# Last layer: residual added on the tensor engine in PSUM, statistics and normalisation read straight from the banks, and the row evacuation of the earlier layers swapped between the vector and scalar engines

A Trainium2 kernel in raw Bass, reviewed for correctness before it was run.

## The reference

~~~python
import numpy as np
import jax
import jax.numpy as jnp
def _softmax(x, axis=-1):
    return jax.nn.softmax(x, axis=axis)
def _gelu(x):
    return jax.nn.gelu(x, approximate=True)
def _silu(x):
    return jax.nn.silu(x)
def _sigmoid(x):
    return jax.nn.sigmoid(x)
def _layernorm(x, axis=-1, eps=1e-05):
    m = jnp.mean(x, axis=axis, keepdims=True)
    v = jnp.var(x, axis=axis, keepdims=True)
    return (x - m) / jnp.sqrt(v + eps)
def _scatter_add(tgt, idx, src, axis=0):
    return tgt.at[idx].add(src)
def _segment_sum(src, seg, n):
    return jax.ops.segment_sum(src, seg, n)
kernel_name = 'mk_gnn_resnorm_d1_gnn_r8_773186'
def setup_inputs(seed: int=0):
    np.random.seed(seed)
    _w = jnp.asarray
    def _rec_inputs():
        import jax
        import jax.numpy as jnp
        _gk = jax.random.key(seed)
        x = -0.000202 + 1 * jax.random.normal(jax.random.fold_in(_gk, 1), (6250, 128), jnp.float32)
        _s = jax.random.randint(jax.random.fold_in(_gk, 2), (50000,), 0, 6250, jnp.int32)
        _d = jax.random.randint(jax.random.fold_in(_gk, 3), (50000,), 0, 6250, jnp.int32)
        _loop = jnp.arange(6250, dtype=jnp.int32)
        src = jnp.concatenate([_s, _d, _loop])
        dst = jnp.concatenate([_d, _s, _loop])
        _o = jnp.argsort(dst, stable=True)
        src = src[_o]
        dst = dst[_o]
        edge_type_8 = jax.random.randint(jax.random.fold_in(_gk, 12), (106250,), 0, 8, jnp.int32)
        return (x, src, dst, edge_type_8)
    x, src, dst, edge_type_8 = _rec_inputs()
    def _L0_gnn_setup():
        import jax, jax.numpy as jnp
        import numpy as np
        N = 6250
        E = 200000
        D = 128
        R = 8
        L = 3
        def _rgcn_layer(x, src, dst, edge_type, W, W_root, b):
            n = x.shape[0]
            out = x @ W_root + b
            x_src = x[src]
            for r in range(R):
                mask = (edge_type == r).astype(x.dtype)
                agg = jax.ops.segment_sum(x_src * mask[:, None], dst, num_segments=n)
                cnt = jax.ops.segment_sum(mask, dst, num_segments=n)
                mean = agg / jnp.maximum(cnt, 1.0)[:, None]
                out = out + mean @ W[r]
            return out
        key = jax.random.key(seed)
        ks = jax.random.split(key, 6)
        x = jax.random.normal(ks[0], (N, D), dtype=jnp.float32)
        edge_index = jax.random.randint(ks[1], (2, E), 0, N)
        edge_type = jax.random.randint(ks[2], (E,), 0, R)
        scale = 1.0 / np.sqrt(D)
        Ws = jax.random.normal(ks[3], (L, R, D, D), dtype=jnp.float32) * scale
        W_roots = jax.random.normal(ks[4], (L, D, D), dtype=jnp.float32) * scale
        bs = jnp.zeros((L, D), dtype=jnp.float32)
        return {'x': x, 'edge_index': edge_index, 'edge_type': edge_type, 'Ws': Ws, 'W_roots': W_roots, 'bs': bs}
    _L0_gnn_all = _L0_gnn_setup()
    _L0_gnn_in = {k: v for k, v in _L0_gnn_all.items() if k in ('Ws', 'W_roots', 'bs')}
    del _L0_gnn_all
    return {'x': x, 'src': src, 'dst': dst, 'edge_type_8': edge_type_8, 'L0_gnn_Ws': _L0_gnn_in['Ws'], 'L0_gnn_W_roots': _L0_gnn_in['W_roots'], 'L0_gnn_bs': _L0_gnn_in['bs']}
def reference(x, src, dst, edge_type_8, L0_gnn_Ws, L0_gnn_W_roots, L0_gnn_bs):
    import jax
    import jax.numpy as jnp
    def _L0_gnn_ref(x, edge_index, edge_type, Ws, W_roots, bs):
        import jax, jax.numpy as jnp
        import numpy as np
        N = 6250
        E = 200000
        D = 128
        R = 8
        L = 3
        def _rgcn_layer(x, src, dst, edge_type, W, W_root, b):
            n = x.shape[0]
            out = x @ W_root + b
            x_src = x[src]
            for r in range(R):
                mask = (edge_type == r).astype(x.dtype)
                agg = jax.ops.segment_sum(x_src * mask[:, None], dst, num_segments=n)
                cnt = jax.ops.segment_sum(mask, dst, num_segments=n)
                mean = agg / jnp.maximum(cnt, 1.0)[:, None]
                out = out + mean @ W[r]
            return out
        src, dst = (edge_index[0], edge_index[1])
        h = x
        for i in range(L):
            h = _rgcn_layer(h, src, dst, edge_type, Ws[i], W_roots[i], bs[i])
            if i < L - 1:
                h = jax.nn.relu(h)
        return h
    edge_index = jnp.stack([src, dst])
    x = _layernorm(x + _L0_gnn_ref(x, edge_index, edge_type_8, L0_gnn_Ws, L0_gnn_W_roots, L0_gnn_bs), axis=-1)
    return x
_drawn_inputs = setup_inputs
def setup_inputs(seed=0):
    import zlib
    import numpy as np
    out = dict(_drawn_inputs(seed))
    spreads = {'L0_gnn_bs': (0.0, 0.1)}
    factors = {}
    for name, (base, spread) in spreads.items():
        noise = np.random.default_rng([zlib.crc32(name.encode()), seed]).standard_normal(out[name].shape)
        drawn = base * np.exp(spread * noise) if base else spread * noise
        out[name] = jnp.asarray(drawn.astype(out[name].dtype))
    for name, factor in factors.items():
        out[name] = (out[name] * factor).astype(out[name].dtype)
    return out
~~~

## The kernel before

This version passed the check below.

Parts that the change does not touch are left out, as marked.

~~~python
from contextlib import ExitStack
import concourse.bass as bass
from concourse import mybir
F32 = mybir.dt.float32
BF16 = mybir.dt.bfloat16
I32 = mybir.dt.int32
ALU = mybir.AluOpType
ACT = mybir.ActivationFunctionType
AX = mybir.AxisListType
N = 6250
E = 106250
D = 128
R = 8
L = 3
P = 128
EPS = 1e-5
RAW = -(-E // (P * P))
FULL = E // (P * P)
TAIL = (E - FULL * P * P) // P
REST = E - FULL * P * P - TAIL * P
CT = 16
GT = 4
G = 26
LOOKS = [0, 4, 8, 13, 17, 21, 26]
AHEAD = G // 2
PAIR = 2 * GT
NU = -(-E // (P * CT))
UNITS = 4
NU += -NU % UNITS
NT = NU * CT
assert NT % (G * GT) == 0
NL = NT // (G * GT)
WIN = 16
KEYS = R * WIN
BN = 8
CELLS = BN * R
BUCKETS = -(-N // BN)
NEAR = WIN // BN + 1
BWIN = 32
PARTS = 3
NO_TYPE = 2000
BLK = 512
NB = -(-N // BLK)
NS = -(-N // P)
TB = BLK // P
BANKS = 6
PER = NU // UNITS // NB
NTAIL = N - (NS - 1) * P
NPAD = N + WIN
BPAD = BUCKETS + BWIN
def rgcn(nc, x, src, dst, typ, Ws, Wr, bs, out, table):
    with ExitStack() as ctx:
        def sb(name, shape, dt):
            return ctx.enter_context(nc.sbuf_tensor(name, shape, dt))
        def sem(name):
            return ctx.enter_context(nc.semaphore(name))
# ... lines 57 to 103 left out
        with ExitStack() as early:
            def sb_early(name, shape, dt):
                return early.enter_context(nc.sbuf_tensor(name, shape, dt))
# ... lines 107 to 116 left out
        f_src, f_dst, f_typ, f_bkt, f_cell = (
            slots[:, G * GT - (n + 1) * RAW:G * GT - n * RAW, :] for n in range(5))
        x_rows = out_t[:, :].rearrange("p (t d) -> p t d", d=D)
        x_again = h_t[:, 0:NS * P].rearrange("p (t d) -> p t d", d=D)
        w_rel = sb("w_rel", [D, R, D], F32)
        w_root = sb("w_root", [D, D], F32)
        bias = sb("bias", [D, 1], F32)
        stats = sb("stats", [P, NS, 6], F32)
        moments = sb("moments", [P, NB * TB, 2], F32)
        std = sb("std", [P, NB * TB], F32)
        rstd = sb("rstd", [P, NB * TB], F32)
        shift = sb("shift", [P, NB * TB], F32)
        ps_a = [ctx.enter_context(nc.psum_tensor(f"ps_a{i}", [P, BLK], F32)) for i in range(2)]
        ps_o = [ctx.enter_context(nc.psum_tensor(f"ps_o{i}", [P, BLK], F32)) for i in range(2)]
        ps_r = [ctx.enter_context(nc.psum_tensor(f"ps_r{i}", [P, BLK], F32)) for i in range(2)]
        ps_c = ps_a + ps_o
        ps_w = [ctx.enter_context(nc.psum_tensor(f"ps_w{i}", [P, BLK], F32)) for i in range(2)]
        dst_in = sem("dst_in")
        typ_in = sem("typ_in")
        src_in = sem("src_in")
        x_in = sem("x_in")
        w_in = sem("w_in")
        table_in = sem("table_in")
# ... lines 140 to 170 left out
        root_added = sem("root_added")
        sums_ready = [sem(f"sums_ready_{e}") for e in ("pe", "act")]
        rows_full = pair("rows_full")
        table_ready = sem("table_ready")
        idx_full = [sem(f"idx_full{q}") for q in range(G)]
        gathered = [sem(f"gathered{q}") for q in range(G)]
        block_full = [sem(f"block_full{i}") for i in range(BANKS)]
        block_free = [sem(f"block_free{i}") for i in range(BANKS)]
        oh_full = pair("oh_full")
        oh_free = pair("oh_free")
        a_full = pair("a_full")
        a_free = sem("a_free")
        sums_full = pair("sums_full")
        sums_free = pair("sums_free")
        added = sem("added")
        o_full = pair("o_full")
        o_free = pair("o_free")
        r_full_act = pair("r_full_act")
        r_full_dve = pair("r_full_dve")
        r_free = pair("r_free")
        h_free = sem("h_free")
        residual_in = sem("residual_in")
        stats_in = sem("stats_in")
        var_ready = sem("var_ready")
        std_ready = sem("std_ready")
        rstd_ready = sem("rstd_ready")
        shift_ready = sem("shift_ready")
        out_full = sem("out_full")
        def take(eng, credit):
            eng.wait_ge(credit, 1)
            eng.sem_inc(credit, -1)
        def load_value(eng, ap, lo, hi, why):
            _, v = nc.values_load_multi_w_load_instructions(
                ap, engines=[eng.engine], min_val=lo, max_val=hi, skip_runtime_bounds_check_because=why)
            return v
        def load_passes(eng):
            return load_value(eng, passes[0:1, 0:1], 1, BUCKETS + 1, "a span of nodes over the window")[0]
        def load_bases(eng, start, n):
            return load_value(eng, base_k[0:1, bass.ds(start, n)], 0, N, "the chip clamps them to N")
        def load_buckets(eng, start, n):
            return load_value(eng, bucket_k[0:1, bass.ds(start, n)], 0, BUCKETS,
                              "the chip clamps them to the number of buckets")
        def block_cols(n):
            return min(BLK, N - n * BLK)
        def tile_rows(n):
            return min(P, N - n * P)
        def blocks_of(n):
            return range(n * TB, min((n + 1) * TB, NS))
        banks = ps_r + ps_a + ps_o
        block = ctx.enter_context(nc.Block())
        @block.sync
        def _(sp):
            cut = FULL * P * P
            sp.wait_ge(raw_cleared, 3)
            for raw, flat, landed in ((raw_dst, dst, dst_in), (raw_src, src, src_in), (raw_typ, typ, typ_in)):
                sp.dma_start(raw[:, 0:FULL, :], flat[0:cut].rearrange("(b p e) -> p b e", p=P, e=P))\
                  .then_inc(landed, 16)
                sp.dma_start(raw[0:TAIL, FULL, :],
                             flat[cut:cut + TAIL * P].rearrange("(p e) -> p e", e=P))\
                  .then_inc(landed, 16)
                sp.dma_start(raw[TAIL:TAIL + 1, FULL, 0:REST],
                             flat[E - REST:E].rearrange("(p e) -> p e", p=1)).then_inc(landed, 16)
                if raw is raw_dst:
                    sp.dma_start(raw[TAIL:TAIL + 1, FULL, REST:P],
                                 flat[E - (P - REST):E].rearrange("(p e) -> p e", p=1)).then_inc(landed, 16)
                    for tile in range(TAIL + 1, NT - FULL * P):
                        sp.dma_start(raw[tile:tile + 1, FULL, :],
                                     flat[E - P:E].rearrange("(p e) -> p e", p=1)).then_inc(landed, 16)
            whole = (NS - 1) * P
            sp.dma_start(x_rows[:, 0:NS - 1, :], x[0:whole, :].rearrange("(t p) d -> p t d", p=P))\
              .then_inc(x_in, 16)
            sp.dma_start(x_rows[0:NTAIL, NS - 1, :], x[whole:N, :]).then_inc(x_in, 16)
            def load_weights(layer, landed):
                sp.dma_start(w_rel[:, :, :], Ws[bass.ds(layer, 1), :, :, :].rearrange("l r k d -> k (l r) d"))\
                  .then_inc(w_in, 16)
                sp.dma_start(w_root[:, :], Wr[bass.ds(layer, 1), :, :].rearrange("l k d -> (l k) d"))\
                  .then_inc(w_in, 16)
                sp.dma_start(bias[:, :], bs[bass.ds(layer, 1), :].rearrange("l d -> d l"))\
                  .then_inc(w_in, 16)
                sp.wait_ge(w_in, landed)
                sp.sem_inc(w_ready, 1)
            load_weights(0, 48)
            with sp.Fori(1, L) as layer:
                for n in range(NB):
                    take(sp, rows_full[n % 2])
                    lo, cols = n * BLK, block_cols(n)
                    if cols == BLK:
                        sp.dma_start(table[lo:lo + BLK, :].rearrange("(t p) d -> p t d", p=P),
                                     rows[:, n * TB:(n + 1) * TB, :]).then_inc(table_in, 16)
                    else:
                        sp.dma_start(table[lo:N, :], rows[0:cols, n * TB, :]).then_inc(table_in, 16)
                sp.wait_ge(table_in, layer * (16 * NB))
                sp.sem_inc(table_ready, 1)
                take(sp, w_used)
                load_weights(layer, layer * 48 + 48)
            take(sp, h_free)
            sp.dma_start(x_again[:, 0:NS - 1, :], x[0:whole, :].rearrange("(t p) d -> p t d", p=P))\
              .then_inc(x_in, 16)
            sp.dma_start(x_again[0:NTAIL, NS - 1, :], x[whole:N, :]).then_inc(x_in, 16)
            for n in range(NB):
                take(sp, out_full)
                lo, cols = n * BLK, block_cols(n)
                if cols == BLK:
                    sp.dma_start(out[lo:lo + BLK, :].rearrange("(t p) d -> p t d", p=P),
                                 rows[:, n * TB:(n + 1) * TB, :]).then_inc(out_in, 16)
                else:
                    sp.dma_start(out[lo:N, :], rows[0:cols, n * TB, :]).then_inc(out_in, 16)
            sp.wait_ge(out_in, 16 * NB)
        @block.gpsimd
        def _(pool):
            nc.gpsimd.memset(raw_typ[:, FULL, :], NO_TYPE).then_inc(raw_cleared, 1)
            nc.gpsimd.memset(raw_dst[:, FULL, :], 0).then_inc(raw_cleared, 1)
            nc.gpsimd.memset(raw_src[:, FULL, :], 0).then_inc(raw_cleared, 1)
            nc.gpsimd.memset(ident[:, :], 0.0).then_inc(const_step, 1)
            nc.gpsimd.memset(eps[:, :], EPS).then_inc(const_ready, 1)
            nc.gpsimd.memset(zeros[:, :], 0.0)
            nc.gpsimd.memset(ones[:, :], 1.0)
            nc.gpsimd.memset(inverse[:, :], 0.0)
            nc.gpsimd.memset(count_k[:, :], 0)
            nc.gpsimd.iota(iota_i[:, :], pattern=[[1, P]], base=0, channel_multiplier=0).then_inc(const_ready, 1)
            pool.wait_ge(const_step, 1)
            nc.gpsimd.affine_select(out=ident[:, :], in_=ident[:, :], compare_op=ALU.not_equal, fill=1.0,
                                    base=0, pattern=[[-1, P]], channel_multiplier=1).then_inc(const_ready, 1)
            def gather_ring(source):
# ... lines 295 to 313 left out
        def _(dve):
            def done(ins):
                ins.then_inc(dve_step, 1)
                dve.wait_ge(dve_step, 1)
                dve.sem_inc(dve_step, -1)
            dve.wait_ge(const_ready, 3)
            nc.vector.tensor_scalar(iota_1[:, :], iota_i[:, :], 1.0, None, ALU.add)
            nc.vector.tensor_copy(iota_bf[:, :, :], iota_i[:, 0:CELLS].unsqueeze(2).broadcast_to([P, CELLS, CT]))
            nc.vector.tensor_copy(ident_bf[:, :], ident[:, :])
            dve.wait_ge(dst_in, 16 * (4 + NT - FULL * P - TAIL - 1))
            nc.vector.tensor_reduce(low_i[:, :], raw_dst[:, :, :], AX.X, ALU.min)
# ... lines 325 to 339 left out
            done(nc.vector.scalar_tensor_tensor(f_cell[:, :, :], node_i[:, :, :], float(R), raw_typ[:, :, :],
                                                ALU.mult, ALU.add))
            dve.sem_inc(bkt_ready, 1)
            for b in range(2):
# ... lines 344 to 387 left out
            def add_counts(start, h):
                take(dve, unit_free[h])
                take(dve, counted)
                here = inverse[:, bass.ds(start, BWIN)]
                nc.vector.tensor_tensor(here, here, ps_c[h][0:CELLS, 0:BWIN], ALU.add).then_inc(counted, 1)
            take(dve, bkt_rows_ready)
            for b in range(2):
# ... lines 395 to 436 left out
            def next_windows():
# ... lines 438 to 440 left out
                done(nc.vector.tensor_scalar(rel_k[:, :], rel_k[:, :], float(WIN), None, ALU.subtract))
            def which_bucket(start, tiles):
                nc.vector.tensor_tensor(
                    oh_bkt[:, 0:tiles, :],
                    brel_k[:, bass.ds(start, tiles)].unsqueeze(2).broadcast_to([P, tiles, NEAR]),
                    iota_bf[:, 0:NEAR, 0].unsqueeze(1).broadcast_to([P, tiles, NEAR]), ALU.is_equal)\
                    .then_inc(weights_step, 1)
            def pick(r, tiles):
                take(dve, weights_full[r])
                take(dve, weights_step)
                nc.vector.tensor_tensor(
# ... lines 452 to 454 left out
                    .then_inc(weights_step, 1)
            def add_parts(start, r, tiles):
                take(dve, weights_step)
                dve.sem_inc(weights_free[r], 1)
                nc.vector.tensor_reduce(weight[:, bass.ds(start, tiles)],
                                        picked[:, 0:tiles, :, :].rearrange("p c w k -> p c (w k)"),
                                        AX.X, ALU.add).then_inc(weights_step, 1)
            def keys():
                done(nc.vector.tensor_tensor(key[:, :], typ_t[:, 0:NT], rel_k[:, :], ALU.add))
# ... lines 464 to 466 left out
            def weigh(first, q, t):
                b, col = q % 2, first + (q * GT + t)
                ins = nc.vector.tensor_scalar(
                    onehot[:, b, t, :], iota_1[:, :], key[:, bass.ds(col, 1)],
                    weight[:, bass.ds(col, 1)], ALU.is_equal, ALU.mult)
                if t + 1 == GT:
                    ins.then_inc(oh_full[b], 1)
            def refill(first, q):
                take(dve, oh_free[q % 2])
                nc.vector.tensor_copy(idx[:, q, :], src_t[:, bass.ds(first + (G + q) * GT, GT)])\
                  .then_inc(idx_full[q], 1)
            def add_out(start, q, t):
                b, at = q // 2 % 2, (q % 2 * GT + t) * WIN
                here = out_t[:, bass.ds(start[t], WIN)]
                take(dve, added)
                nc.vector.tensor_tensor(here, here, ps_o[b][:, at:at + WIN], ALU.add).then_inc(added, 1)
            def slot(first, q):
                looks = q in LOOKS[:-1]
                if looks:
                    u = LOOKS.index(q) - 2
                    r, lo = u % 2, LOOKS[u % (len(LOOKS) - 1)]
                    tiles = (LOOKS[u % (len(LOOKS) - 1) + 1] - lo) * GT
                    at = first + ((lo if u >= 0 else lo - G) + AHEAD) * GT
                if q < G:
                    refill(first, q)
                    cells(first + AHEAD * GT, q)
                if looks:
                    which_bucket(at, tiles)
                if q >= 2:
                    start = load_bases(dve, first + (q - 2) * GT, GT)
# ... lines 497 to 499 left out
                for t in range(GT):
# ... lines 501 to 504 left out
                    if looks and t == 0:
                        pick(r, tiles)
                    if looks and t == 2:
                        add_parts(at, r, tiles)
                if looks:
                    take(dve, weights_step)
# ... lines 511 to 524 left out
                            take(dve, weights_step)
                    take(dve, root_added)
                    with dve.Fori(0, NL) as it:
                        first = it * (G * GT)
                        for q in range(2):
                            for t in range(GT):
                                weigh(first, q, t)
                        for q in range(G + 2):
                            slot(first, q)
                    dve.wait_ge(added, 1)
                    for s in sums_ready:
                        dve.sem_inc(s, 1)
                    for r in range(2):
                        take(dve, weights_full[r])
                        dve.sem_inc(weights_free[r], 1)
                    take(dve, windows_free)
                    next_windows()
            dve.sem_inc(added, 1)
            take(dve, first_ready)
            with dve.Fori(0, L - 1):
                layer_sums()
                for n in range(0, NB, 2):
                    take(dve, block_full[n % BANKS])
                    part, tiles = tile_rows(n * TB), len(blocks_of(n))
                    done(nc.vector.tensor_scalar(
                        rows[0:part, n * TB:n * TB + tiles, :],
                        banks[n % BANKS][0:part, 0:tiles * D].rearrange("p (t d) -> p t d", d=D),
                        0.0, None, ALU.max))
                    dve.sem_inc(rows_full[0], 1)
                    dve.sem_inc(block_free[n % BANKS], 1)
                first_windows()
            layer_sums()
            def add_residual(n):
                b, part, tiles = n % BANKS, tile_rows(n * TB), len(blocks_of(n))
                take(dve, block_full[b])
                nc.vector.tensor_tensor(
                    rows[0:part, n * TB:n * TB + tiles, :], x_again[0:part, n * TB:n * TB + tiles, :],
                    banks[b][0:part, 0:tiles * D].rearrange("p (t d) -> p t d", d=D), ALU.add)\
                    .then_inc(residual_in, 1)
            def take_stats(n):
                dve.wait_ge(residual_in, n + 1)
                dve.sem_inc(block_free[n % BANKS], 1)
                for s in blocks_of(n):
                    part = tile_rows(s)
                    ins = nc.vector.bn_stats(stats[0:part, s, :], rows[0:part, s, :])
                ins.then_inc(stats_in, 1)
            def take_moments(n):
                dve.wait_ge(stats_in, n + 1)
                for s in blocks_of(n):
                    part = tile_rows(s)
                    ins = nc.vector.bn_aggr(moments[0:part, s, :], stats[0:part, s, :])
                ins.then_inc(var_ready, 1)
            def invert(n):
                dve.wait_ge(std_ready, n + 1)
                part, lo, hi = tile_rows(n * TB), n * TB, n * TB + len(blocks_of(n))
                nc.vector.reciprocal(rstd[0:part, lo:hi], std[0:part, lo:hi]).then_inc(rstd_ready, 1)
                dve.wait_ge(rstd_ready, n + 1)
                nc.vector.scalar_tensor_tensor(shift[0:part, lo:hi], moments[0:part, lo:hi, 0], -1.0,
                                               rstd[0:part, lo:hi], ALU.mult, ALU.mult)\
                    .then_inc(shift_ready, 1)
            dve.wait_ge(x_in, 64)
            for n in range(NB + 3):
                if n < NB:
                    add_residual(n)
                if 0 <= n - 1 < NB:
                    take_stats(n - 1)
                if 0 <= n - 2 < NB:
                    take_moments(n - 2)
                if 0 <= n - 3:
                    invert(n - 3)
        @block.scalar
        def _(act):
            def done(ins):
                ins.then_inc(act_step, 1)
                act.wait_ge(act_step, 1)
                act.sem_inc(act_step, -1)
            act.sem_inc(a_free, 1)
            act.wait_ge(const_ready, 3)
            nc.scalar.activation(std[:, 0:1], eps[:, :], ACT.Sqrt)
            def to_columns(to):
                for b in range(2):
                    lo, hi = b * BLK, min((b + 1) * BLK, RAW * P)
                    take(act, r_full_act[b])
                    done(nc.scalar.copy(to[:, lo:hi], ps_r[b][:, 0:hi - lo]))
                    act.sem_inc(r_free[b], 1)
            act.wait_ge(src_in, 16 * 3)
            done(nc.scalar.copy(f_src[:, :, :], raw_src[:, :, :]))
            act.sem_inc(src_ready, 1)
            to_columns(src_t)
            early = G - -(-5 * RAW // GT)
            for q in range(early):
                nc.scalar.copy(idx[:, q, :], src_t[:, q * GT:(q + 1) * GT]).then_inc(idx_full[q], 1)
            act.wait_ge(typ_in, 16 * 3)
            done(nc.scalar.activation(f_typ[:, :, :], raw_typ[:, :, :], ACT.Copy, bias=1.0, scale=float(WIN)))
            act.sem_inc(typ_ready, 1)
            to_columns(rel_t)
# ... lines 621 to 626 left out
            def root_block(n, b):
                cols = block_cols(n)
                take(act, r_full_act[b])
                done(nc.scalar.activation(out_t[:, n * BLK:n * BLK + cols], ps_r[b][:, 0:cols],
                                          ACT.Identity, bias=bias[:, 0:1]))
                act.sem_inc(r_free[b], 1)
            def clear_pad():
                done(nc.scalar.activation(out_t[:, N:NPAD], ident[:, 0:WIN], ACT.Copy, scale=0.0))
            nc.scalar.copy(src_t[:, NT:NT + G * GT], src_t[:, 0:G * GT])
            take(act, base_ready)
# ... lines 637 to 640 left out
            act.sem_inc(first_ready, 1)
            for n in range(NB):
                b, cols = n % 2, block_cols(n)
                take(act, r_full_act[b])
                done(nc.scalar.copy(h_t[:, n * BLK:n * BLK + cols], ps_r[b][:, 0:cols]))
                act.sem_inc(r_free[b], 1)
            for n in range(NB):
                root_block(n, n % 2)
            clear_pad()
            take(act, passes_ready[1])
            count_of = load_passes(act)
            def turned(q, bank):
                b = q % 2
                take(act, r_full_act[b])
                act.sem_inc(cell_free[b], 1)
                take(act, turned_free[b])
                nc.scalar.copy(oh_cell_t[:, b, :], bank[0:CELLS, :]).then_inc(turned_full[b], 1)
            def evacuate(q):
                a, b, at = q % 2, q // 2 % 2, q % 2 * GT
                take(act, a_full[a])
                act.sem_inc(oh_free[a], 1)
                if q % 2 == 0:
                    take(act, sums_free[b])
                nc.scalar.copy(sums[:, b, :, at:at + GT, :].rearrange("p r t w -> p t r w"),
                               ps_a[a][:, :].rearrange("p (t r w) -> p t r w", r=R, t=GT))\
                  .then_inc(a_free if q % 2 == 0 else sums_full[b], 1)
            def layer_sums():
                with act.Fori(0, count_of):
                    act.sem_inc(root_added, 1)
                    for q in range(AHEAD):
                        turned(q + 1, banks[q % 4])
                    with act.Fori(0, NL):
                        evacuate(0)
                        for q in range(G):
                            if q + 1 < G:
                                evacuate(q + 1)
                            if q >= 1:
                                turned(q - 1, ps_r[(q - 1) % 2])
                        turned(G - 1, ps_r[1])
                    take(act, sums_ready[1])
            with act.Fori(0, L - 1):
                layer_sums()
                for n in range(1, NB, 2):
                    take(act, block_full[n % BANKS])
                    part, tiles = tile_rows(n * TB), len(blocks_of(n))
                    done(nc.scalar.activation(
                        rows[0:part, n * TB:n * TB + tiles, :],
                        banks[n % BANKS][0:part, 0:tiles * D].rearrange("p (t d) -> p t d", d=D), ACT.Relu))
                    act.sem_inc(rows_full[1], 1)
                    act.sem_inc(block_free[n % BANKS], 1)
                done(nc.scalar.activation(h_t[:, 0:N], out_t[:, 0:N], ACT.Relu))
                act.sem_inc(h_ready, 1)
                for n in range(NB):
                    root_block(n, n % 2)
                clear_pad()
            act.sem_inc(h_free, 1)
            layer_sums()
            for n in range(NB + 1):
                if n < NB:
                    part, lo, hi = tile_rows(n * TB), n * TB, n * TB + len(blocks_of(n))
                    act.wait_ge(var_ready, n + 1)
                    nc.scalar.activation(std[0:part, lo:hi], moments[0:part, lo:hi, 1], ACT.Sqrt,
                                         bias=eps[0:part, 0:1]).then_inc(std_ready, 1)
                if n > 0:
                    act.wait_ge(shift_ready, n)
                    for s in blocks_of(n - 1):
                        part = tile_rows(s)
                        ins = nc.scalar.activation(rows[0:part, s, :], rows[0:part, s, :], ACT.Identity,
                                                   bias=shift[0:part, s:s + 1], scale=rstd[0:part, s:s + 1])
                    ins.then_inc(out_full, 1)
        @block.tensor
        def _(pe):
            for b in range(2):
                pe.sem_inc(r_free[b], 1)
                pe.sem_inc(sums_free[b], 1)
                pe.sem_inc(o_free[b], 1)
                pe.sem_inc(turned_free[b], 1)
                pe.sem_inc(cell_free[b], 1)
                pe.sem_inc(weights_free[b], 1)
            pe.wait_ge(const_ready, 3)
            def to_columns(raw):
                for b in range(2):
                    take(pe, r_free[b])
                    for n in range(b * TB, min((b + 1) * TB, RAW)):
                        ins = nc.tensor.transpose(ps_r[b][:, (n - b * TB) * P:(n - b * TB + 1) * P],
                                                  raw[:, n, :], ident[:, :])
                    ins.then_inc(r_full_act[b], 1)
            take(pe, src_ready)
            to_columns(f_src)
            take(pe, low_ready)
            for b in range(2):
                take(pe, r_free[b])
                for n in range(b * TB, min((b + 1) * TB, RAW)):
                    ins = nc.tensor.matmul(ps_r[b][0:1, (n - b * TB) * P:(n - b * TB + 1) * P],
                                           low[:, n:n + 1], ident[:, :], start=True, stop=True)
                ins.then_inc(r_full_dve[b], 1)
            take(pe, rel_ready)
            to_columns(f_dst)
# ... lines 739 to 742 left out
            take(pe, r_free[0])
            nc.tensor.matmul(ps_r[0][0:1, 0:P], most_span[:, :], ident[:, :], start=True, stop=True)\
                .then_inc(r_full_dve[0], 1)
            for b in range(2):
                lo, hi = b * BLK, min((b + 1) * BLK, NT)
                take(pe, r_free[b])
                nc.tensor.matmul(ps_r[b][:, 0:hi - lo], ones[:, :], over_f[:, lo:hi], start=True, stop=True)\
                    .then_inc(r_full_dve[b], 1)
            take(pe, typ_ready)
# ... lines 752 to 755 left out
            def give_r():
                for b in range(2):
                    pe.sem_inc(r_free[b], 1)
            def send_blocks(transpose):
                for n in range(NB):
                    if n >= BANKS:
                        take(pe, block_free[n % BANKS])
                    for s in blocks_of(n):
                        ins = transpose(banks[n % BANKS], s, (s - n * TB) * P, tile_rows(s))
                    ins.then_inc(block_full[n % BANKS], 1)
                for i in range(BANKS):
                    take(pe, block_free[i])
            def to_rows(bank, s, at, part):
                return nc.tensor.transpose(bank[0:part, at:at + D], out_t[:, s * P:s * P + part], ident[:, :])
            def root_block(n, b):
                take(pe, r_free[b])
                nc.tensor.matmul(ps_r[b][:, 0:block_cols(n)], w_root[:, :],
                                 h_t[:, n * BLK:n * BLK + block_cols(n)],
                                 start=True, stop=True).then_inc(r_full_act[b], 1)
            def count_units():
                for h in range(UNITS):
                    take(pe, unit_full[h])
                    for t in range(CT):
                        ins = nc.tensor.matmul(ps_c[h][0:CELLS, 0:BWIN], count_cell[:, h, :, t],
                                               count_bkt[:, h, :, t], start=(t == 0), stop=(t == CT - 1))
                    ins.then_inc(unit_free[h], 1)
            take(pe, passes_ready[0])
            count_of = load_passes(pe)
            rest = load_value(pe, passes[0:1, 3:4], NU // UNITS - (NB - 1) * PER, BUCKETS * NU,
                              "what the other blocks leave of it")[0]
            pe.wait_ge(x_in, 32)
            for n in range(NB):
                b = n % 2
                take(pe, r_free[b])
                for s in blocks_of(n):
                    part, at = tile_rows(s), (s - n * TB) * P
                    ins = nc.tensor.transpose(ps_r[b][:, at:at + part], x_rows[0:part, s, :],
                                              ident[0:part, 0:part])
                ins.then_inc(r_full_act[b], 1)
                if n == 0 or PER > 1:
                    with pe.Fori(0, rest if n == 0 else PER):
# ... lines 797 to 802 left out
            for n in range(NB):
                root_block(n, n % 2)
            def turn(q, bank):
                b = q % 2
                take(pe, cell_full[b])
                for t in range(GT):
                    ins = nc.tensor.matmul(bank[0:CELLS, t * P:(t + 1) * P], oh_cell[:, b, :, t], ident_bf[:, :],
                                           start=True, stop=True)
                ins.then_inc(r_full_act[b], 1)
            def look_up(start, q):
                b = (q + G) % 2
# ... lines 814 to 819 left out
                for t in range(GT):
                    at = ((q % G - LOOKS[u]) * GT + t) * NEAR * PARTS
                    ins = nc.tensor.matmul(ps_w[r][:, at:at + NEAR * PARTS], oh_cell_t[:, b, t * P:(t + 1) * P],
                                           inv_parts[:, bass.ds(bucket[t], NEAR), :].rearrange("p w k -> p (w k)"),
                                           start=True, stop=True)
                ins.then_inc(turned_free[b], 1)
                if q % G + 1 == LOOKS[u + 1]:
                    nc.tensor.matmul(ps_w[r][:, BLK - 1:BLK], zeros[:, :], zeros[:, 0:1], start=True, stop=True)\
                        .then_inc(weights_full[r], 1)
            done_of = pe.alloc_register("gathers_done")
            pe.reg_mov(done_of, 0)
            def sum_edges(q, target):
# ... lines 832 to 836 left out
                for t in range(GT):
                    ins = nc.tensor.matmul(ps_a[b][:, t * KEYS:(t + 1) * KEYS], ring[:, q, t, :],
                                           onehot[:, b, t, :], start=True, stop=True)
                ins.then_inc(a_full[b], 1)
            def apply_types(u):
                b = u % 2
                take(pe, sums_full[b])
                take(pe, o_free[b])
                for r in range(R):
                    ins = nc.tensor.matmul(ps_o[b][:, 0:PAIR * WIN], w_rel[:, r, :],
                                           sums[:, b, r, :, :].rearrange("p t w -> p (t w)"),
                                           start=(r == 0), stop=(r == R - 1))
                ins.then_inc(o_full[b], 1)
            def layer_sums():
                take_r()
                with pe.Fori(0, count_of):
                    take(pe, windows_full)
                    turn(G - AHEAD, banks[0])
                    turn(G - AHEAD + 1, banks[1])
                    for q in range(-AHEAD, 0):
                        if q + 2 < 0:
                            turn(q + 2 + G, banks[(q + 2 + AHEAD) % 4])
                        look_up(AHEAD * GT, q)
                    with pe.Fori(0, NL) as it:
# ... lines 861 to 867 left out
                            if q % 2 == 1:
                                apply_types(q // 2)
                            if q >= 1:
                                turn(q - 1, ps_r[(q - 1) % 2])
                            if q >= 2:
                                look_up(after, q - 2)
                        turn(G - 1, ps_r[1])
                        look_up(after, G - 2)
                        look_up(after, G - 1)
                    pe.sem_inc(windows_free, 1)
                    take(pe, sums_ready[0])
            with pe.Fori(0, L - 1):
                layer_sums()
                pe.sem_inc(w_used, 1)
                send_blocks(to_rows)
                give_r()
                take(pe, w_ready)
                take(pe, h_ready)
                for n in range(NB):
                    root_block(n, n % 2)
            layer_sums()
            send_blocks(to_rows)
_INS = ["x", "src", "dst", "edge_type_8", "L0_gnn_Ws", "L0_gnn_W_roots", "L0_gnn_bs"]
def kernel(**inputs):
    import numpy as _np
    import concourse.bacc as _bacc
    from concourse import mybir as _mybir
    from concourse.bass_utils import run_bass_kernel_spmd as _run
    nc = _bacc.Bacc("TRN2", target_bir_lowering=False, num_devices=1)
    arrays, args = {}, []
    for name in _INS:
        a = _np.ascontiguousarray(inputs[name])
        arrays[f"in_{name}"] = a
        args.append(nc.dram_tensor(f"in_{name}", a.shape, _mybir.dt.from_np(a.dtype), kind="ExternalInput").ap())
    out = nc.dram_tensor("out_rows", (N, D), F32, kind="ExternalOutput").ap()
    table = nc.dram_tensor("node_table", (N, D), F32, kind="Internal").ap()
    rgcn(nc, *args, out, table)
    r = _run(nc, [arrays], core_ids=[0])
    return r.results[0]["out_rows"]
~~~

## The change

The final stage should stop copying each block to SBUF before the layer norm. The tensor engine transposes `out_t` with an identity matmul and accumulates the residual `x_again` onto it in the same PSUM group. The vector engine then takes `bn_stats` from the bank, and the normalised rows are written once, the last tile of each block by the vector engine and the others by the scalar engine. The sync engine frees a bank once both have finished, and in the earlier layers the even and odd blocks change hands to balance the two engines.

~~~diff
--- before.py
+++ after.py
@@ -188,15 +188,15 @@
         r_full_act = pair("r_full_act")
         r_full_dve = pair("r_full_dve")
         r_free = pair("r_free")
         h_free = sem("h_free")
-        residual_in = sem("residual_in")
         stats_in = sem("stats_in")
         var_ready = sem("var_ready")
         std_ready = sem("std_ready")
         rstd_ready = sem("rstd_ready")
         shift_ready = sem("shift_ready")
         out_full = sem("out_full")
+        out_full_dve = sem("out_full_dve")
         def take(eng, credit):
             eng.wait_ge(credit, 1)
             eng.sem_inc(credit, -1)
         def load_value(eng, ap, lo, hi, why):
@@ -267,9 +267,12 @@
             sp.dma_start(x_again[:, 0:NS - 1, :], x[0:whole, :].rearrange("(t p) d -> p t d", p=P))\
               .then_inc(x_in, 16)
             sp.dma_start(x_again[0:NTAIL, NS - 1, :], x[whole:N, :]).then_inc(x_in, 16)
             for n in range(NB):
-                take(sp, out_full)
+                if len(blocks_of(n)) > 1:
+                    take(sp, out_full)
+                take(sp, out_full_dve)
+                sp.sem_inc(block_free[n % BANKS], 1)
                 lo, cols = n * BLK, block_cols(n)
                 if cols == BLK:
                     sp.dma_start(out[lo:lo + BLK, :].rearrange("(t p) d -> p t d", p=P),
                                  rows[:, n * TB:(n + 1) * TB, :]).then_inc(out_in, 16)
@@ -542,32 +545,25 @@
             dve.sem_inc(added, 1)
             take(dve, first_ready)
             with dve.Fori(0, L - 1):
                 layer_sums()
-                for n in range(0, NB, 2):
+                for n in range(1, NB, 2):
                     take(dve, block_full[n % BANKS])
                     part, tiles = tile_rows(n * TB), len(blocks_of(n))
                     done(nc.vector.tensor_scalar(
                         rows[0:part, n * TB:n * TB + tiles, :],
                         banks[n % BANKS][0:part, 0:tiles * D].rearrange("p (t d) -> p t d", d=D),
                         0.0, None, ALU.max))
-                    dve.sem_inc(rows_full[0], 1)
+                    dve.sem_inc(rows_full[1], 1)
                     dve.sem_inc(block_free[n % BANKS], 1)
                 first_windows()
             layer_sums()
-            def add_residual(n):
-                b, part, tiles = n % BANKS, tile_rows(n * TB), len(blocks_of(n))
-                take(dve, block_full[b])
-                nc.vector.tensor_tensor(
-                    rows[0:part, n * TB:n * TB + tiles, :], x_again[0:part, n * TB:n * TB + tiles, :],
-                    banks[b][0:part, 0:tiles * D].rearrange("p (t d) -> p t d", d=D), ALU.add)\
-                    .then_inc(residual_in, 1)
+            def tile_of(n, s):
+                return banks[n % BANKS][0:tile_rows(s), (s - n * TB) * D:(s - n * TB + 1) * D]
             def take_stats(n):
-                dve.wait_ge(residual_in, n + 1)
-                dve.sem_inc(block_free[n % BANKS], 1)
+                take(dve, block_full[n % BANKS])
                 for s in blocks_of(n):
-                    part = tile_rows(s)
-                    ins = nc.vector.bn_stats(stats[0:part, s, :], rows[0:part, s, :])
+                    ins = nc.vector.bn_stats(stats[0:tile_rows(s), s, :], tile_of(n, s))
                 ins.then_inc(stats_in, 1)
             def take_moments(n):
                 dve.wait_ge(stats_in, n + 1)
                 for s in blocks_of(n):
@@ -581,18 +577,23 @@
                 dve.wait_ge(rstd_ready, n + 1)
                 nc.vector.scalar_tensor_tensor(shift[0:part, lo:hi], moments[0:part, lo:hi, 0], -1.0,
                                                rstd[0:part, lo:hi], ALU.mult, ALU.mult)\
                     .then_inc(shift_ready, 1)
-            dve.wait_ge(x_in, 64)
+            def normalise_last(n):
+                dve.wait_ge(shift_ready, n + 1)
+                s = blocks_of(n)[-1]
+                part = tile_rows(s)
+                nc.vector.tensor_scalar(rows[0:part, s, :], tile_of(n, s), rstd[0:part, s:s + 1],
+                                        shift[0:part, s:s + 1], ALU.mult, ALU.add).then_inc(out_full_dve, 1)
             for n in range(NB + 3):
                 if n < NB:
-                    add_residual(n)
+                    take_stats(n)
+                if 0 <= n - 2 < NB:
+                    invert(n - 2)
                 if 0 <= n - 1 < NB:
-                    take_stats(n - 1)
+                    take_moments(n - 1)
                 if 0 <= n - 2 < NB:
-                    take_moments(n - 2)
-                if 0 <= n - 3:
-                    invert(n - 3)
+                    normalise_last(n - 2)
         @block.scalar
         def _(act):
             def done(ins):
                 ins.then_inc(act_step, 1)
@@ -679,15 +680,15 @@
                         turned(G - 1, ps_r[1])
                     take(act, sums_ready[1])
             with act.Fori(0, L - 1):
                 layer_sums()
-                for n in range(1, NB, 2):
+                for n in range(0, NB, 2):
                     take(act, block_full[n % BANKS])
                     part, tiles = tile_rows(n * TB), len(blocks_of(n))
                     done(nc.scalar.activation(
                         rows[0:part, n * TB:n * TB + tiles, :],
                         banks[n % BANKS][0:part, 0:tiles * D].rearrange("p (t d) -> p t d", d=D), ACT.Relu))
-                    act.sem_inc(rows_full[1], 1)
+                    act.sem_inc(rows_full[0], 1)
                     act.sem_inc(block_free[n % BANKS], 1)
                 done(nc.scalar.activation(h_t[:, 0:N], out_t[:, 0:N], ACT.Relu))
                 act.sem_inc(h_ready, 1)
                 for n in range(NB):
@@ -702,13 +703,14 @@
                     nc.scalar.activation(std[0:part, lo:hi], moments[0:part, lo:hi, 1], ACT.Sqrt,
                                          bias=eps[0:part, 0:1]).then_inc(std_ready, 1)
                 if n > 0:
                     act.wait_ge(shift_ready, n)
-                    for s in blocks_of(n - 1):
-                        part = tile_rows(s)
-                        ins = nc.scalar.activation(rows[0:part, s, :], rows[0:part, s, :], ACT.Identity,
-                                                   bias=shift[0:part, s:s + 1], scale=rstd[0:part, s:s + 1])
-                    ins.then_inc(out_full, 1)
+                    for s in blocks_of(n - 1)[:-1]:
+                        at = (s - (n - 1) * TB) * D
+                        ins = nc.scalar.activation(rows[:, s, :], banks[(n - 1) % BANKS][:, at:at + D],
+                                                   ACT.Identity, bias=shift[:, s:s + 1], scale=rstd[:, s:s + 1])
+                    if len(blocks_of(n - 1)) > 1:
+                        ins.then_inc(out_full, 1)
         @block.tensor
         def _(pe):
             for b in range(2):
                 pe.sem_inc(r_free[b], 1)
@@ -885,9 +887,15 @@
                 take(pe, h_ready)
                 for n in range(NB):
                     root_block(n, n % 2)
             layer_sums()
-            send_blocks(to_rows)
+            def with_residual(bank, s, at, part):
+                nc.tensor.matmul(bank[0:part, at:at + D], out_t[:, s * P:s * P + part], ident[:, :],
+                                 start=True, stop=False)
+                return nc.tensor.matmul(bank[0:part, at:at + D], ident[0:part, 0:part], x_again[0:part, s, :],
+                                        start=False, stop=True)
+            pe.wait_ge(x_in, 64)
+            send_blocks(with_residual)
 _INS = ["x", "src", "dst", "edge_type_8", "L0_gnn_Ws", "L0_gnn_W_roots", "L0_gnn_bs"]
 def kernel(**inputs):
     import numpy as _np
     import concourse.bacc as _bacc
~~~

## The check

The check is the build for the chip, then a run in the instruction-level simulator with its race detector on. The run must end, and the outputs must be finite and agree with the reference within bounds. The ways it can end:

A. it passes
B. a data race: two accesses to the same memory (SBUF, PSUM or DRAM) that nothing orders, a PSUM bank conflict among them
C. a semaphore race: a wait that different increments can meet, or an increment or clear that is not ordered with a wait and can change what the wait sees
D. deadlock or hang: instructions wait on each other for ever, whether the build finds the cycle, the simulator stops, or the run times out
E. NaN or inf turns up in an output or on the way
F. wrong values: finite, but they differ from the reference by more than the check allows
G. a read of memory that was never written or still holds another tile's data, or an access out of bounds
H. the build refuses the kernel: no space, an operand or instruction that the hardware rules do not allow, or a check of the builder such as low-precision accumulation
I. the chip stops the program with an error

## The review, before the run

**Shapes and layout.** N = 6250 gives NB = 13, NS = 49, TB = 4 and BANKS = 6. Block 12 holds one tile of 106 rows.
- The first matmul of `with_residual` gives `out_t` transposed, [part, 128]. The second, `ident[0:part, 0:part]` against `x_again[0:part, s, :]`, gives x rows s·128 onwards. Both are fp32 and the orientation is right.
- `blocks_of(12)[:-1]` is empty. Both the scalar engine's increment and SP's `take(sp, out_full)` are guarded by `len(...) > 1`, so both sides count 12. `out_full_dve` counts 13 on both sides.

**PSUM accumulation.** Each tile runs `start=True` then `start=False` before the next tile of the bank starts. Clearing the bank's written-bits therefore never interrupts an open group. Both matmuls cover the same partitions, including the 106-row tile. Safe.

**Residual load.** `x_in` reaches 32 at the start and 64 after the reload, and the reader is now PE with `pe.wait_ge(x_in, 64)`. SP reloads over `h_t` only after `h_free`. The scalar engine gives that after taking every root block, so PE has finished reading `h_t`. Safe.

**Bank credits.** Bank 0 carries blocks 0, 6 and 12, and the other banks two blocks each. PE takes `block_free` for n = 6..12 and once more per bank, which makes 13. SP gives 13, each after both consumers of the block. At most one credit per bank is outstanding.

**Deadlock.** `take_stats(n)` with n ≥ 6 needs block n−6 released.
- `normalise_last(n-6)` is issued in vector iteration n−4.
- The scalar part of block n−6 needs `var_ready` ≥ n−4, from `take_moments(n-5)`, also in iteration n−4.
- `invert(n-2)` needs `std_ready` ≥ n−1, which depends on `take_moments(n-2)` in iteration n−1.

No cycle. The loop's last trips issue nothing past block 12.

**Swapped halves.** Six is even, so block parity equals bank parity. The scalar engine takes banks 0, 2, 4 and feeds `rows_full[0]` seven times. The vector engine takes banks 1, 3, 5 and feeds `rows_full[1]` six times. SP's takes match. The handover of `block_full` to the vector engine in the last layer mirrors the old one and is separated by `layer_sums`.

**SBUF ordering.** `rows` is rewritten only after the earlier table stores completed and fed the gathers. `rstd`, `shift` and `moments` are covered by `rstd_ready`, `shift_ready` and `std_ready`. Two [P,1] fp32 scalars with one PSUM tensor input are allowed.

**Numerics.** x·rstd − mean·rstd in fp32 is the same formula as before.

**Least trusted place.** For one block, two engines read one PSUM bank with nothing between them. The vector engine waits `dve.wait_ge(shift_ready, n + 1)` and reads `tile_of(n, s)` for the last tile. The scalar engine waits for the same count of `shift_ready` and reads `banks[(n - 1) % BANKS][:, at:at + D]` for the first three tiles. Take block 0 in bank `ps_r[0]`: vector reads columns 384–511, scalar reads columns 0–383, over the same 128 partitions.

The scalar engine also waits for `var_ready` of block n+1, but the vector engine issues that `take_moments` just before `normalise_last(n)`. The scalar square root and activations therefore run beside the vector read. The join at SP comes after both are done. This repeats for blocks 0 to 11.

The columns are disjoint and both accesses are reads, so no byte is raced. The Trainium skill's page "PSUM — Partial Sum Buffer" nevertheless counts any two engines in one bank and quadrant at once as a collision, scalar reads against vector reads included. In the shown parts of the previous version each engine kept a bank to itself between handovers, so its pass does not show this is tolerated. The remaining doubt is whether the detector counts read against read. Dividing the work by whole blocks, or ordering one read after the other, would close it.

Chances: A 0.39, B 0.52, C 0.02, D 0.02, E 0.01, F 0.01, G 0.01, H 0.01, I 0.01.

Forecast: B

## The result

The version failed with a data race.

~~~text
PsumBankConflict: PSUM bank conflict (core 0): Activation READ(ps_r0) and the earlier DVE READ(ps_r0) both use PSUM bank 4, partitions 0-31, and nothing orders them: the earlier instruction is DVE instruction #6988 and engine Activation is only synchronized with DVE instructions through #6987. Two engines may not access one 2048-byte PSUM bank within the same 32-partition quadrant at the same time, reads included and whether or not their bytes overlap (here partitions 0-127 on DVE and 0-127 on Activation): the bank is one single-ported RAM per partition and the hardware does not arbitrate. On trn2 the NEFF runs to completion and NRT reports TRAINIUM_NC_ERROR_TYPE_PSUM_COLLISION (NRT_EXEC_COMPLETED_WITH_ERR, code 1004), a colliding read can return corrupted data and a colliding Activation or DVE write is mostly dropped; measured for every pairing of a PE write, an Activation read or write and a DVE read or write in one block, clean across quadrants and across banks. Order the two with a semaphore wait, or put them on different banks. (neuron-cc's scheduler fences such pairs, in a pass concourse does not run; Tile serializes the accesses to each PSUM bank.)
Prior Instruction I-6978 : DVE TensorScalarPtr wait:S[shift_ready]>=1 out=[dt.float32@ring_set+384:[[13312, 128], [1, 128]]] in=[dt.float32@ps_r0_set+384:[[512, 128], [1, 128]], dt.float32@rstd_set+3:[[52, 128], [1, 1]], dt.float32@shift_set+3:[[52, 128], [1, 1]]] op0=AluOpType.mult reverse0=False op1=AluOpType.add reverse1=False apply_transpose=False is_tensor_scalar_addr=False is_scalar_tensor_tensor=False is_tensor_tensor_scan=False negate_second_output=False  update:S[out_full_dve]++1
Current Instruction I-8345 : ACT Activation wait:S[shift_ready]>=1 out=[dt.float32@ring_set:[[13312, 128], [1, 128]]] in=[dt.float32@ps_r0_set:[[512, 128], [1, 128]], dt.float32@shift_set:[[52, 128], [1, 1]], dt.float32@rstd_set:[[52, 128], [1, 1]], 0] func=ActivationFunctionType.Identity 
~~~

## The repair

A later version passed the same check. Against the failing version:

~~~diff
--- before.py
+++ after.py
@@ -189,19 +189,18 @@
         r_full_dve = pair("r_full_dve")
         r_free = pair("r_free")
         h_free = sem("h_free")
         stats_in = sem("stats_in")
         var_ready = sem("var_ready")
         std_ready = sem("std_ready")
         rstd_ready = sem("rstd_ready")
         shift_ready = sem("shift_ready")
         out_full = sem("out_full")
-        out_full_dve = sem("out_full_dve")
         def take(eng, credit):
             eng.wait_ge(credit, 1)
             eng.sem_inc(credit, -1)
         def load_value(eng, ap, lo, hi, why):
             _, v = nc.values_load_multi_w_load_instructions(
                 ap, engines=[eng.engine], min_val=lo, max_val=hi, skip_runtime_bounds_check_because=why)
             return v
         def load_passes(eng):
             return load_value(eng, passes[0:1, 0:1], 1, BUCKETS + 1, "a span of nodes over the window")[0]
@@ -262,21 +261,19 @@
                 sp.wait_ge(table_in, layer * (16 * NB))
                 sp.sem_inc(table_ready, 1)
                 take(sp, w_used)
                 load_weights(layer, layer * 48 + 48)
             take(sp, h_free)
             sp.dma_start(x_again[:, 0:NS - 1, :], x[0:whole, :].rearrange("(t p) d -> p t d", p=P))\
               .then_inc(x_in, 16)
             sp.dma_start(x_again[0:NTAIL, NS - 1, :], x[whole:N, :]).then_inc(x_in, 16)
             for n in range(NB):
-                if len(blocks_of(n)) > 1:
-                    take(sp, out_full)
-                take(sp, out_full_dve)
+                take(sp, out_full)
                 sp.sem_inc(block_free[n % BANKS], 1)
                 lo, cols = n * BLK, block_cols(n)
                 if cols == BLK:
                     sp.dma_start(out[lo:lo + BLK, :].rearrange("(t p) d -> p t d", p=P),
                                  rows[:, n * TB:(n + 1) * TB, :]).then_inc(out_in, 16)
                 else:
                     sp.dma_start(out[lo:N, :], rows[0:cols, n * TB, :]).then_inc(out_in, 16)
             sp.wait_ge(out_in, 16 * NB)
         @block.gpsimd
@@ -572,33 +569,25 @@
                 ins.then_inc(var_ready, 1)
             def invert(n):
                 dve.wait_ge(std_ready, n + 1)
                 part, lo, hi = tile_rows(n * TB), n * TB, n * TB + len(blocks_of(n))
                 nc.vector.reciprocal(rstd[0:part, lo:hi], std[0:part, lo:hi]).then_inc(rstd_ready, 1)
                 dve.wait_ge(rstd_ready, n + 1)
                 nc.vector.scalar_tensor_tensor(shift[0:part, lo:hi], moments[0:part, lo:hi, 0], -1.0,
                                                rstd[0:part, lo:hi], ALU.mult, ALU.mult)\
                     .then_inc(shift_ready, 1)
-            def normalise_last(n):
-                dve.wait_ge(shift_ready, n + 1)
-                s = blocks_of(n)[-1]
-                part = tile_rows(s)
-                nc.vector.tensor_scalar(rows[0:part, s, :], tile_of(n, s), rstd[0:part, s:s + 1],
-                                        shift[0:part, s:s + 1], ALU.mult, ALU.add).then_inc(out_full_dve, 1)
-            for n in range(NB + 3):
+            for n in range(NB + 2):
                 if n < NB:
                     take_stats(n)
-                if 0 <= n - 2 < NB:
+                if 0 <= n - 2:
                     invert(n - 2)
                 if 0 <= n - 1 < NB:
                     take_moments(n - 1)
-                if 0 <= n - 2 < NB:
-                    normalise_last(n - 2)
         @block.scalar
         def _(act):
             def done(ins):
                 ins.then_inc(act_step, 1)
                 act.wait_ge(act_step, 1)
                 act.sem_inc(act_step, -1)
             act.sem_inc(a_free, 1)
             act.wait_ge(const_ready, 3)
             nc.scalar.activation(std[:, 0:1], eps[:, :], ACT.Sqrt)
@@ -698,24 +687,24 @@
             layer_sums()
             for n in range(NB + 1):
                 if n < NB:
                     part, lo, hi = tile_rows(n * TB), n * TB, n * TB + len(blocks_of(n))
                     act.wait_ge(var_ready, n + 1)
                     nc.scalar.activation(std[0:part, lo:hi], moments[0:part, lo:hi, 1], ACT.Sqrt,
                                          bias=eps[0:part, 0:1]).then_inc(std_ready, 1)
                 if n > 0:
                     act.wait_ge(shift_ready, n)
-                    for s in blocks_of(n - 1)[:-1]:
-                        at = (s - (n - 1) * TB) * D
-                        ins = nc.scalar.activation(rows[:, s, :], banks[(n - 1) % BANKS][:, at:at + D],
-                                                   ACT.Identity, bias=shift[:, s:s + 1], scale=rstd[:, s:s + 1])
-                    if len(blocks_of(n - 1)) > 1:
-                        ins.then_inc(out_full, 1)
+                    for s in blocks_of(n - 1):
+                        at, part = (s - (n - 1) * TB) * D, tile_rows(s)
+                        ins = nc.scalar.activation(rows[0:part, s, :], banks[(n - 1) % BANKS][0:part, at:at + D],
+                                                   ACT.Identity, bias=shift[0:part, s:s + 1],
+                                                   scale=rstd[0:part, s:s + 1])
+                    ins.then_inc(out_full, 1)
         @block.tensor
         def _(pe):
             for b in range(2):
                 pe.sem_inc(r_free[b], 1)
                 pe.sem_inc(sums_free[b], 1)
                 pe.sem_inc(o_free[b], 1)
                 pe.sem_inc(turned_free[b], 1)
                 pe.sem_inc(cell_free[b], 1)
                 pe.sem_inc(weights_free[b], 1)
~~~

## Which parts matter

Each of these was run through the same check:

- only the part of the repair at lines 271 to 273 (from `if len(blocks_of(n)) > 1:`) of the failing version: failed with a data race, as before
- only the part of the repair at lines 594 to 595 (from `if 0 <= n - 2 < NB:`) of the failing version: deadlocked ("DeadlockException: Deadlock detected! / simulate(): machine quiescent with 17 timeline(s) still parked — deadlock: /   core 0 I-14404: parked on SemWait { wait: SyncWait { sync_type: semaphore, id: 215, ant_name: Some("block_free0"), wait_mode: sem_ge_imm, wait_value: Some(1), wait_reg: None }, receive_overhead_ns: 12 }")
- only the part of the repair at lines 707 to 712 (from `for s in blocks_of(n - 1)[:-1]:`) of the failing version: failed with a data race, as before
- the repair without its part at lines 198 to 198 (from `out_full_dve = sem("out_full_dve")`) of the failing version: passed the check
- the repair without its part at lines 707 to 712 (from `for s in blocks_of(n - 1)[:-1]:`) of the failing version: deadlocked ("DeadlockException: Deadlock detected! / simulate(): machine quiescent with 5 timeline(s) still parked — deadlock: /   core 0 I-14444: parked on SemWait { wait: SyncWait { sync_type: semaphore, id: 215, ant_name: Some("block_free0"), wait_mode: sem_ge_imm, wait_value: Some(1), wait_reg: None }, receive_overhead_ns: 12 }")

## Why

The fault is the split of one block's normalisation between two engines that read the same PSUM bank.
- The vector engine's `normalise_last(n)` runs `dve.wait_ge(shift_ready, n + 1)` and then reads `tile_of(n, s)` for the block's last tile.
- The scalar engine runs `act.wait_ge(shift_ready, n)` and then reads `banks[(n - 1) % BANKS][:, at:at + D]` for the other tiles.

Both waits can be met at the same moment, and neither read waits for the other.

The tool's message is block 0. Both instructions carry `wait:S[shift_ready]>=1`, which is n = 0 in `normalise_last` and n = 1 in the scalar loop. The vector read is `ps_r0_set+384` with `rstd_set+3`, so s = 3. The scalar read starts at `ps_r0_set`, with the tile-0 statistics. Bank `ps_r[0]` is `banks[0]`, and both reads cover partitions 0-127.

The scalar engine's other wait does not help. Before its activations for block 0 it waits for `var_ready` of block 1, which comes from `take_moments(1)`. The vector loop issues that in trip n = 2, directly before `normalise_last(0)`. This fits the message: the scalar engine is synchronised "through #6987" and the conflicting read is #6988. The message does not name #6987, so that match is an inference from code order.

The later joins do not help either: SP takes `out_full` and `out_full_dve` after both reads have finished, and the next counts of `var_ready` and `std_ready` order later instructions, not these two reads.

The part that removes the conflict is the deletion at lines 594 to 595, the call of `normalise_last`. After it only the scalar engine reads a block's bank between that block's `shift_ready` and SP's release of the bank. The vector engine's earlier `bn_stats` read comes before that through `stats_in`, the moments and `shift_ready`. This is a cure, because the second reader is gone.

The deletion cannot stand alone, and the runs show what must go with it.
- **Alone, it deadlocked on `block_free0`.** SP's `take(sp, out_full_dve)` stands before `sp.sem_inc(block_free[n % BANKS], 1)`. With nothing left to raise `out_full_dve`, SP stops at block 0. PE then waits for that credit before block 6. Lines 271 to 273 remove SP's take.
- **Without lines 707 to 712, the rest deadlocked on `block_free0` too.** The scalar engine still skips its `out_full` increment for block 12, which has one tile, so it gives 12. SP now takes 13. SP stops at block 12, before its increment, and PE's closing `take(pe, block_free[i])` for bank 0 never returns. Those lines also hand the last tile of every block to the scalar engine.

Lines 271 to 273 alone, and lines 707 to 712 alone, each still failed with a data race, because `normalise_last` remained. The messages of those runs are not printed. In the second, both engines would also write the same last-tile rows, so the reported pair may differ.

Removing the `out_full_dve` semaphore at line 198 is tidying: the repair passed without that edit. The deleted definition, and `range(NB + 2)` together with the shorter guard on `invert`, change nothing by the code once the call is gone. None was run on its own.

The printed message reports one conflict. By the code, blocks 1 to 11 repeat it, and block 12 does not because the scalar engine reads none of its tiles. Keeping the split and ordering the two reads with a semaphore is not run.

## On a chip

Yes, wherever the two reads overlap in time. The tool's message and the Trainium skill's page "PSUM — Partial Sum Buffer" both say that a scalar read and a vector read of one bank and quadrant raise `PSUM_COLLISION`, that the run ends with status 1004, and that colliding reads can return wrong data. How often these short reads would meet on a chip is not shown.

## The review in hindsight

The forecast was right. The deciding step was to compare the two waits and see that "The scalar engine waits for the same count of `shift_ready`", so neither read stands behind the other. The review then checked the one wait that might have ordered them, `var_ready` of block n+1, and noted that the vector engine issues that `take_moments` just before `normalise_last(n)`. The message's #6987 and #6988 agree with this, and the block, the bank and the vector engine's columns it worked out are those in the message, where the scalar read is the first of its three tiles.

It left A at 0.39 because it was unsure that the detector counts a read against a read. The page it cited already counts scalar reads against vector reads as a collision, which supported a smaller share. Its suggestion to divide the work by whole blocks is close to the repair, which gives every tile to the scalar engine; the suggestion itself was not run.

## What to carry to other kernels

When work on a PSUM bank is divided between the vector and scalar engines within the same 32-partition quadrant, check that a wait orders one engine's access behind the other's, even if both only read and their columns are disjoint. Two engines that wait for the same semaphore count are ordered after the producer, but that wait does not order them against each other. A wait on an earlier instruction of the other engine does not cover what that engine issues after it. When one reader is taken out, recount every credit it raised: here the two partial repairs that took out the vector engine's read but left SP a take with no matching increment deadlocked.
